# A change to a kernel

A Trainium2 kernel in raw Bass. Each change is traced through the code before it is run; then its result is given, and at the end why.

## The inputs

From the reference program:

~~~python
kernel_name = 'mk_xattn_ffn_d2_seqx_r4_9ff374'
~~~

The reference program's inputs, by name, type and shape:

~~~text
x: float32 [2, 512, 1024]
ctx_4096: float32 [2, 1024, 1024]
mask_BxSxS2_ff0: float32 [2, 512, 1024]
L0_xattn_x1_scale: float32 [1]
L0_xattn_x1_zp: float32 [1]
L0_xattn_x2_scale: float32 [1]
L0_xattn_x2_zp: float32 [1]
L0_ffn_W: float32 [1024, 1024]
L0_ffn_b: float32 [1024]
L0_ffn_A: float32 [8, 16, 1024]
L0_ffn_B: float32 [8, 1024, 16]
L0_ffn_router_W: float32 [8, 1024]
L0_ffn_router_b: float32 [8]
L1_xattn_wq: float32 [1024, 4096]
L1_xattn_wk: float32 [1024, 1024]
L1_xattn_wv: float32 [1024, 1024]
L1_xattn_wo: float32 [4096, 1024]
L1_ffn_W_up: float32 [1024, 1024]
L1_ffn_gate_w: float32 [4, 1024]
L1_ffn_expert_bias: float32 [4]
L1_ffn_lora_A: float32 [4, 8, 1024]
L1_ffn_lora_B: float32 [4, 1024, 8]
~~~

## The kernel

This version passes the check below. Parts that the changes do not touch are left out, as marked.

~~~python
from contextlib import ExitStack
import concourse.bass as bass
from concourse import mybir
F32 = mybir.dt.float32
F32R = mybir.dt.float32r
BF16 = mybir.dt.bfloat16
F16 = mybir.dt.float16
I32 = mybir.dt.int32
ALU = mybir.AluOpType
ACT = mybir.ActivationFunctionType
AX = mybir.AxisListType.X
MAGIC = 12582912.0
EPS = 1e-5
LOWEST = -3.4028234663852886e38
class Signal:
    def __init__(self, nc, ctx, name, order, step=1):
        self.sem = ctx.enter_context(nc.semaphore(name))
        self.step = step
        self.value = {key: (n + 1) * step for n, key in enumerate(order)}
        self.last = len(order) * step
# ... lines 21 to 24 left out
def f32(ap):
    return ap.bitcast(F32)
def mm3(e, dst, lh, ll, rh, rl, start, stop):
    e.matmul(dst, ll, rh, start=start, stop=False)
    e.matmul(dst, lh, rl, start=False, stop=False)
    return e.matmul(dst, lh, rh, start=False, stop=stop)
# ... lines 31 to 77 left out
UP_ON_DVE = [2, 3]
UP_LOAD_AT = {(62, 0): 0, (62, 1): 1, (62, 2): 2, (62, 3): 3, (63, 0): 4, (63, 3): 5, (64, 0): 6, (64, 1): 7}
def build_in(nc, ctx, A, out):
    def alloc(stack, name, shape, dt=F32):
        return stack.enter_context(nc.sbuf_tensor(name, shape, dt))
    def signal(name, order, step=1):
        return Signal(nc, ctx, name, list(order), step)
    ps = ctx.enter_context(nc.psum_tensor("ps", [128, 8, 512], F32))
# ... lines 86 to 90 left out
    def bank(b):
        return ps[:, b, :]
    def pair(b):
        return fl(ps[:, b:b + 2, :])
    identf = alloc(ctx, "identf", [128, 128])
# ... lines 96 to 100 left out
    one = ExitStack()
# ... lines 102 to 129 left out
    two = ExitStack()
# ... lines 131 to 149 left out
    vsb = alloc(two, "vsb", [128, 16, 128], F16)
    wol = alloc(two, "wol", [128, 2, 2, 512], F32R)
    ua = alloc(two, "ua", [128, 512])
    ta = alloc(two, "ta", [128, 512])
    two.close()
    at_cosq = ExitStack()
    alloc(at_cosq, "pad_cosq", [128, 68 * 256])
    raw3c = alloc(at_cosq, "raw3c", [128, 1024])
    at_cosq.close()
    at_ua = ExitStack()
    alloc(at_ua, "pad_ua", [128, 186 * 256])
    raw3b = alloc(at_ua, "raw3b", [128, 1024])
    at_ua.close()
    three = ExitStack()
    upb = alloc(three, "upb", [128, 1, 2, 1024], F32R)
    ag_raw = alloc(three, "ag_raw", [128, 288])
    ag = alloc(three, "ag", [128, 8, 2, 36], F32R)
    alloc(three, "pad0", [128, 160])
    raw3a = alloc(three, "raw3a", [128, 1024])
    alloc(three, "pad2", [128, 1024])
    upc = alloc(three, "upc", [128, 1, 2, 1024], F32R)
    alloc(three, "pad3", [128, 2048])
    upd = alloc(three, "upd", [128, 1, 2, 1024], F32R)
    h4 = alloc(three, "h4", [128, 2, 1024])
    x3 = alloc(three, "x3", [128, 3, 1024])
    lbr = alloc(three, "lbr", [128, 1024])
    h4h = alloc(three, "h4h", [128, 2, 8, 128], F32R)
# ... lines 177 to 191 stand in the diff
    def turned(H):
        return pT[:, 1 - H % 2, :, :]
    def h2(k, hl):
        return h2s[:, :, hl, k, :]
    def x_tile(i):
        return x_lo[:, i, :] if i < 4 else x_hi[:, i - 4, :]
    def slot(c, hl):
        s = c % 9
        if s == 6:
            return spare[:, hl, :]
        return slots[:, s if s < 6 else s - 1, hl, :]
    def vhl(o, hl):
        return vhl_sb[:, o, hl, :]
    def temp(key):
        t = TEMP[key]
        return tmp[:, t, :] if t < 3 else (cosk if t == 3 else sink)[:, :]
    def split_dst(key, hl):
        n = int(key[1:])
        if key[0] == "c":
            return slot(n, hl)
        return (wl if hl else wh)[:, n % 2, :]
    def raw_src(key):
        n = int(key[1:])
        if key[0] == "x":
            return A["ctx"][n // 8, n % 8]
        if key[0] == "c":
            return A["ctxT"][n // 8, n % 8] if n < 16 else A["W"][n - 16]
# ... lines 219 to 291 left out
    t_z = signal("t_z", range(8))
    t_l3 = signal("t_l3", [(i, nh) for i in range(8) for nh in range(2)])
# ... lines 294 to 317 left out
    v_xa = signal("v_xa", [(q, i) for q in range(2, 66) for i in range(4)])
# ... lines 319 to 321 left out
    v_z = signal("v_z", range(8))
    v_zl = signal("v_zl", range(8))
    v_y = signal("v_y", [(i, nh) for i in range(8) for nh in range(2)])
    v_lbz = signal("v_lbz", ["lbr"])
    v_zz = signal("v_zz", ["zs"])
# ... lines 327 to 340 left out
    a_up = signal("a_up", range(8))
    a_ag = signal("a_ag", ["ag"])
    a_lb = signal("a_lb", ["lb"])
    a_h4 = signal("a_h4", range(8))
    a_g = signal("a_g", range(8))
    a_z = signal("a_z", range(8))
# ... lines 347 to 354 left out
    p_up = signal("p_up", [k for k in range(8) if k not in UP_ON_DVE])
    p_ag = signal("p_ag", ["ag"])
    p_lb = signal("p_lb", ["lb"])
    d_raw = [signal(f"d_raw{r}", [k for k in RAW_ORDER if RAW_SLOT[k] == r], 16) for r in range(3)]
    d_const = {n: signal(f"d_{n}", [n], 16) for n in ("cosk", "sink", "identf", "identb", "onesb", "scal", "bias", "rw",
                                                      "rb", "cosq", "sinq", "ag", "lb", "eb")}
    d_x = [signal(f"d_x{i}", ["load", "store"] if i > 3 else ["load"], 16) for i in range(8)]
# ... lines 362 to 374 left out
    d_y = [[signal(f"d_y{sl}{nh}", [i for i in range(8) if i % 2 == sl], 16) for nh in range(2)] for sl in range(2)]
# ... lines 376 to 382 left out
    def up_done(e, k):
        if k in UP_ON_DVE:
            e.wait_ge(v_up.sem, v_up[k])
        else:
            e.wait_ge(p_up.sem, p_up[k])
    def weights_split(e):
        e.wait_ge(p_lo.sem, p_lo.last)
        e.wait_ge(v_lo.sem, v_lo.last)
    def sync_program(e):
# ... lines 392 to 396 left out
        def load(name, dst):
            e.dma_start(dst, A[name]).then_inc(d_const[name].sem, 16)
# ... lines 399 to 409 left out
        load("cosk", cosk[:, :])
        load("sink", sink[:, :])
        load("scal", scal[:, 0:4])
# ... lines 413 to 417 left out
        load("identf", identf[:, :])
        load("identb", identb[:, :])
        load("onesb", onesb[:, :])
        for group in steps():
# ... lines 422 to 453 left out
            if s == 55:
                e.wait_ge(v_l0.sem, v_l0[1, 7, 1])
                e.dma_start(ctab[:, :], A["bias"]).then_inc(d_const["bias"].sem, 16)
                load("rw", small[:, 64:128])
                load("rb", small[:, 40:56])
# ... lines 459 to 471 left out
        def store_x2(i):
            e.wait_ge(v_x2.sem, v_x2[i, 1])
            e.dma_start(x2_d[i], x_tile(i)).then_inc(d_x[i].sem, 16)
        def store_h(tile):
            b, i = tile // 4, tile % 4
            for j in range(2):
                e.wait_ge(v_klo.sem, v_klo[tile, j])
                e.dma_start(h_d[b, :, i, j, :, :], f32(khl[:, j, :, :])).then_inc(d_khl[j].sem, 16)
# ... lines 480 to 505 left out
            e.dma_start(mask[:, i, :], A["mask"][b * 4 + i]).then_inc(d_m[i].sem, 16)
        def load_x3(i):
            e.wait_ge(d_xs[i % 4].sem, d_xs[i % 4][i // 4])
            if i >= 3:
                e.wait_ge(v_y.sem, v_y[i - 3, 1])
            e.dma_start(x3[:, i % 3, :], x3_d[i]).then_inc(d_x3[i % 3].sem, 16)
        def load_up(k):
            if k > 2:
                up_done(e, UP_BEFORE[k])
            elif k == 0:
                e.wait_ge(p_wlo.sem, p_wlo[W_AT["o", 62, 1]])
            elif k == 1:
                e.wait_ge(p_qlo.sem, p_qlo.last)
            else:
                e.wait_ge(v_qr.sem, v_qr.last)
            e.dma_start(raw3(k), A["up"][k]).then_inc(d_r3[UP_SLOT[k]].sem, 16)
        e.wait_ge(t_kv.sem, t_kv[63])
        weights_split(e)
        for n in range(4):
            load_w(("q", n))
        for i in range(4):
            store_h(i)
        e.wait_ge(t_lt.sem, t_lt[1])
        e.wait_ge(t_fm.sem, t_fm[5, 1])
        load_h(0, 0)
        load_h(0, 1)
        e.wait_ge(t_htr.sem, t_htr["h", 3])
# ... lines 533 to 547 stand in the diff
            e.wait_ge(d_vhl[o].sem, d_vhl[o].last)
        load("cosq", cosq[:, :])
        load("sinq", sinq[:, :])
        load_k(0)
        load_mask(0, 0)
        store_h(6)
        load_v(0)
        store_x2(7)
        store_h(7)
        for i in range(1, 4):
            load_mask(0, i)
        e.wait_ge(t_htr.sem, t_htr.last)
        turn_p(0)
        for p in range(66):
            if p % 4 == 0:
                load_k(p // 4 + 1)
            if 2 * p + 6 < 128:
                load_w(("q", 2 * p + 6))
            if has_wo(p + 1) and p < 62:
                load_w(("o", p + 1, 0))
                load_w(("o", p + 1, 1))
# ... lines 569 to 575 stand in the diff
                    for o in range(2):
                        e.wait_ge(d_khl[o].sem, d_khl[o].last)
                if 4 * p + w + 1 < 256:
                    turn_p(4 * p + w + 1)
                if 61 <= p <= 63 and w == 2:
                    load_w(("o", p + 2, 0))
                    load_w(("o", p + 2, 1))
                if w == 0 and 1 <= p <= 64 and (p - 1) % 4 == 3:
                    load_v((p - 1) // 4 + 1)
                if p == 29:
                    e.wait_ge(t_q.sem, t_q[31, w])
                    load_h(1, w)
                if (p, w) in UP_LOAD_AT:
                    load_up(UP_LOAD_AT[p, w])
                for i in ([w + 2] if w < 2 and p == 31 else [w - 2] if w >= 2 and p == 30 else []):
                    e.wait_ge(v_max.sem, v_max[124 + i])
                    load_mask(1, i)
                if p == 63 and w == 2:
                    load_x3(1)
                    load_x3(2)
                if has_wo(p) and p % 32 == 1 and p > 1:
                    b = p // 32 - 1
                    e.wait_ge(v_xa.sem, v_xa[p, w])
                    e.dma_start(x3_d[4 * b + w], xa[:, w, :]).then_inc(d_xs[w].sem, 16)
                    if b == 0:
                        e.wait_ge(d_xs[w].sem, d_xs[w][0])
                        e.dma_start(xa[:, w, :], x2_d[4 + w]).then_inc(d_xa[w].sem, 16)
            if p == 62:
                e.wait_ge(t_q.sem, t_q.last)
# ... lines 605 to 611 stand in the diff
        for i in range(8):
            for nh in range(2):
                e.wait_ge(v_y.sem, v_y[i, nh])
                e.dma_start(out[i, :, nh * 512:nh * 512 + 512], y[:, i % 2, nh * 512:nh * 512 + 512]).then_inc(
                    d_y[i % 2][nh].sem, 16)
            if i + 3 < 8:
                load_x3(i + 3)
        for sl in range(2):
            for nh in range(2):
                e.wait_ge(d_y[sl][nh].sem, d_y[sl][nh].last)
    def tensor_program(e):
        def kv_products(group):
            b = group[0] // 32
            for k, s in group_order(group):
                c = 8 * b + k
                if len(group) > 1 and s == group[0]:
                    e.wait_ge(a_hi.sem, a_hi[f"c{c}"])
                    lo_done(e, f"c{c}")
                n, half = s // 2, s % 2
                if k == 0 and half == 0:
                    e.wait_ge(a_hi.sem, a_hi[f"w{n}"])
                    lo_done(e, f"w{n}")
                if k == 0 and s >= 5:
                    if s - 5 in KS:
                        e.wait_ge(v_kr.sem, v_kr[s - 5])
                    else:
                        e.wait_ge(v_klo.sem, v_klo[s - 5])
                m = mm3(e, bank(KV_BANKS[s % 5]), wh[:, n % 2, k * 128:k * 128 + 128], wl[:, n % 2, k * 128:k * 128 + 128],
# ... lines 640 to 643 left out
        def a_turn(tile):
# ... lines 645 to 651 left out
            pb = bank(7).bitcast(BF16)
# ... lines 653 to 655 left out
        def l0_product(b):
# ... lines 657 to 662 left out
            for nh in range(2):
                for k in range(8):
                    m = e.matmul(bank(4 + nh), onesb[:, :], bq[:, k, nh * 512:nh * 512 + 512], start=k == 0, stop=k == 7)
                m.then_inc(t_l0.sem, 1)
            for n in range(8):
# ... lines 668 to 672 left out
                for k in range(8):
                    m = e.matmul(bank(L0_BANKS[n % 3]), a1T[:, k, i * 128:i * 128 + 128], bq[:, k, nh * 512:nh * 512 + 512],
                                 start=k == 0, stop=k == 7)
                m.then_inc(t_l0.sem, 1)
        def turn_tile(key, bk):
            e.wait_ge(v_h.sem, v_h[key])
            for j in range(8):
                m = e.transpose(ps[:, bk + j // 4, j % 4 * 128:j % 4 * 128 + 128], temp(key)[:, j * 128:j * 128 + 128],
                                identf[:, :])
            m.then_inc(t_htr.sem, 1)
        def ffn_turn(tile):
            if 0 < tile < 4 or tile > 4:
                e.wait_ge(v_h2.sem, v_h2[tile - 1])
            elif tile == 0:
                e.wait_ge(d_const["identf"].sem, 16)
# ... lines 688 to 698 left out
        def router_end(b):
# ... lines 700 to 706 left out
            for k in range(8):
                m = e.matmul(ps[:, 7 - b, 0:8], temp(("r", b))[:, k * 128:k * 128 + 128], small[:, 64 + k * 8:72 + k * 8],
# ... lines 709 to 719 left out
        def lora_t(b):
# ... lines 721 to 726 left out
            for k in range(8):
                m = mm3(e, bank(7), wh[:, 0, k * 128:k * 128 + 128], wl[:, 0, k * 128:k * 128 + 128], h2(k, 0),
                        h2(k, 1), k == 0, k == 7)
            m.then_inc(t_lt.sem, 1)
        def ffn_main(tile, k, nh, bk):
            i = tile % 4
            m = mm3(e, bank(bk), h2s[:, i, 0, k, :], h2s[:, i, 1, k, :],
# ... lines 734 to 747 left out
        def ffn_end(tile):
# ... lines 749 to 754 left out
            for nh in range(2):
                mm3(e, bank(FFN_BANKS[tile][nh]), ts_sb[:, 0, i * 128:i * 128 + 128], ts_sb[:, 1, i * 128:i * 128 + 128],
# ... lines 757 to 807 left out
        def q_part(H, w, bk=5):
# ... lines 809 to 819 left out
            for k in (2 * w, 2 * w + 1):
                sl = (2 * H + k // 4) % 3
                c = k % 4 * 128
                m = mm3(e, bank(bk), wqh[:, sl, c:c + 128], wql[:, sl, c:c + 128], hT(k, 0), hT(k, 1), k == 0, k == 7)
            m.then_inc(t_q.sem, 1)
        def scores(n):
# ... lines 826 to 835 left out
            for nh in range(2):
                m = mm3(e, bank(n % 2 * 2 + nh), qsb[:, o, 0, i * 128:i * 128 + 128], qsb[:, o, 1, i * 128:i * 128 + 128],
                        ksb[:, G % 2, 0, nh * 512:nh * 512 + 512], ksb[:, G % 2, 1, nh * 512:nh * 512 + 512], True, True)
            m.then_inc(t_s.sem, 1)
        def values(H):
# ... lines 841 to 848 left out
            for k in range(8):
                m = mm3(e, bank(4), vsb[:, k, :], vsb[:, 8 + k, :],
                        turned(H)[:, k, :], turned(H)[:, 8 + k, :], k == 0, k == 7)
            m.then_inc(t_av.sem, 1)
        def wo_part(q, i):
# ... lines 854 to 861 left out
            elif i < 2:
                e.wait_ge(v_xa.sem, v_xa[q - 1, i + 2])
            else:
                e.wait_ge(v_xa.sem, v_xa[q, i - 2])
            for hd in range(2):
                o = (2 * j + hd) % 3
                m = mm3(e, bank(6 + i % 2), osb[:, o, 0, i * 128:i * 128 + 128], osb[:, o, 1, i * 128:i * 128 + 128],
                        woh[:, nh, hd, :], wol[:, nh, hd, :], hd == 0, hd == 1)
            m.then_inc(t_wo.sem, 1)
        def turn3(i):
            sl = i % 2
            e.wait_ge(v_h4.sem, v_h4[i])
            if i == 0:
                e.wait_ge(v_max.sem, v_max.last)
            else:
                e.wait_ge(v_h4l.sem, v_h4l[i - 1])
            for j in range(8):
                m = e.transpose(ps[:, 2 + j // 4, j % 4 * 128:j % 4 * 128 + 128], h4[:, sl, j * 128:j * 128 + 128],
                                identf[:, :])
            m.then_inc(t_h4.sem, 1)
        def gate(i):
            sl = i % 2
            e.wait_ge(v_h4l.sem, v_h4l[i])
            if i == 0:
                e.wait_ge(p_ag.sem, p_ag["ag"])
                e.wait_ge(v_qr.sem, v_qr.last)
            else:
                e.wait_ge(v_g.sem, v_g[i - 1, 0])
            if i == 2:
                e.wait_ge(v_xa.sem, v_xa.last)
            bk = gate_bank(i)
            for k in range(8):
                e.matmul(ps[:, bk, 0:72], h4h[:, sl, k, :], ag[:, k, :, :].rearrange("p a b -> p (a b)"), start=k == 0,
                         stop=False)
                m = e.matmul(ps[:, bk, 0:36], h4l[:, sl, k, :], ag[:, k, 0, :], start=False, stop=k == 7)
            m.then_inc(t_g.sem, 1)
        def main3(i, k, nh, bk):
            sl = i % 2
            if i == 0 and nh == 0:
                up_done(e, k)
            if k == 0 and nh == 0:
                e.wait_ge(v_h4l.sem, v_h4l[i])
            if k == 0:
                if i > 1:
                    e.wait_ge(v_y.sem, v_y[i - 2, nh])
                elif i == 0:
                    e.wait_ge(v_max.sem, v_max.last)
                elif nh == 0:
                    e.wait_ge(v_olo.sem, v_olo.last)
                else:
# ... lines 912 to 917 stand in the diff
        e.wait_ge(v_rt.sem, v_rt[1, 3])
        for w in range(4):
            q_part(1, w, 6)
        h_turn(7)
        for n in range(3):
            scores(n)
            if n:
                q_part(2, 2 * n - 2)
                q_part(2, 2 * n - 1)
        for p in range(66):
            for w in range(4):
                if (p, w) == (64, 0):
                    turn3(0)
                if VALUES_AT.get(p) == w:
                    values(p - 1)
                if (p, w) == (64, 0):
                    for k in range(4):
                        main3(0, k, 0, 0)
                    turn3(1)
                if 1 <= p < 62:
                    q_part(p + 2, w, 6 if p == 1 else 5)
                if w:
                    wo_part(p, w)
                if p == 65 and w in (1, 3):
                    gate(w // 2)
                if 4 * p + w + 3 < 256:
                    scores(4 * p + w + 3)
                if w == 0:
                    wo_part(p, 0)
                if w == 2 and p == 65:
                    for k in range(4, 8):
                        main3(0, k, 0, 0)
            if p == 63:
                values(62)
        for i in range(8):
            sl = i % 2
# ... lines 954 to 977 stand in the diff
        def split_lo(key):
            e.wait_ge(a_hi.sem, a_hi[key])
            tt(split_dst(key, 1), raw[:, RAW_SLOT[key], :], f32(split_dst(key, 0)), ALU.subtract).then_inc(v_lo.sem, 1)
        def rope(src, cos, sin, u, t):
            tt(u, src, cos, ALU.mult)
            tt(t[0:64], src[64:128], sin[64:128], ALU.mult)
            return tt(t[64:128], src[0:64], sin[0:64], ALU.mult)
        def layernorm(key, x, dst):
            n = LN_AT[key]
            c = sm[:, n % 4, :]
            e.bn_stats(c[:, 0:6], x[:, 0:512])
            e.bn_stats(c[:, 6:12], x[:, 512:1024]).then_inc(v_ln.sem, 1)
            e.wait_ge(v_ln.sem, v_ln[n, 0])
            e.bn_aggr(c[:, 12:14], c[:, 0:12]).then_inc(v_ln.sem, 1)
            e.wait_ge(v_ln.sem, v_ln[n, 1])
            e.tensor_scalar(c[:, 14:15], c[:, 13:14], EPS, None, ALU.add).then_inc(v_ln.sem, 1)
            e.wait_ge(a_sqrt.sem, a_sqrt[n])
            e.reciprocal(c[:, 16:17], c[:, 15:16]).then_inc(v_ln.sem, 1)
            e.wait_ge(v_ln.sem, v_ln[n, 3])
            e.tensor_scalar(c[:, 17:18], c[:, 16:17], c[:, 16:17], c[:, 14:15], ALU.mult, ALU.mult).then_inc(v_ln.sem, 1)
            e.wait_ge(v_ln.sem, v_ln[n, 4])
            e.tensor_scalar(c[:, 18:19], c[:, 17:18], -0.5, 1.5, ALU.mult, ALU.add).then_inc(v_ln.sem, 1)
            e.wait_ge(v_ln.sem, v_ln[n, 5])
            e.tensor_scalar(c[:, 19:20], c[:, 18:19], c[:, 16:17], None, ALU.mult).then_inc(v_ln.sem, 1)
            e.wait_ge(v_ln.sem, v_ln[n, 6])
            return e.tensor_scalar(dst, x, c[:, 12:13], c[:, 19:20], ALU.subtract, ALU.mult)
        def quantise(key, q, src, rs, z, dst):
            e.tensor_scalar(q, src, scal[:, rs:rs + 1], scal[:, z:z + 1], ALU.mult, ALU.add).then_inc(v_q.sem, 1)
# ... lines 1006 to 1010 left out
        def kv_end(s):
# ... lines 1012 to 1022 left out
            rope(bank(KV_BANKS[s % 5]), cosk[:, cs], sink[:, cs], u_sb[:, o, :], t_sb[:, :]).then_inc(v_kr.sem, 1)
        def v_scale(s):
            G, o = s // 4, s % 2
            c = vsc[:, 16:24]
            e.reduce_max(c[:, o:o + 1], bank(KV_BANKS[s % 5]), AX, apply_absolute_value=True).then_inc(v_sc.sem, 1)
# ... lines 1028 to 1035 left out
            e.tensor_scalar(c[:, 4:5], c[:, 3:4], 2.0 ** -14, None, ALU.mult).then_inc(v_sc.sem, 1)
            e.wait_ge(v_sc.sem, v_sc[G, 4])
            e.tensor_scalar(vsc[:, G:G + 1], c[:, 4:5], 2.0 ** -15, None, ALU.mult).then_inc(v_sc.sem, 1)
            e.reciprocal(c[:, 5:6], c[:, 4:5]).then_inc(v_sc.sem, 1)
        def v_end(s):
            e.wait_ge(a_vh.sem, a_vh[s])
            e.scalar_tensor_tensor(out=vhl(s % 2, 1), in0=bank(KV_BANKS[s % 5]), scalar=vsc[:, 21:22], in1=vhl(s % 2, 0),
                                   op0=ALU.mult, op1=ALU.subtract).then_inc(v_klo.sem, 1)
        def x_norm(tile):
            e.wait_ge(d_x[tile].sem, d_x[tile]["load"])
# ... lines 1046 to 1059 left out
        def l0_end(b):
            rows = R[:, 4 * b:4 * b + 4]
            e.wait_ge(a_rs.sem, a_rs[4 * b + 3])
            e.tensor_scalar(rows, rows, scal[:, 7:8], None, ALU.mult).then_inc(v_rows.sem, 1)
            for nh in range(2):
                e.wait_ge(t_l0.sem, t_l0[b, "c", nh])
                e.tensor_scalar(ctab[:, nh * 512:nh * 512 + 512], bank(4 + nh), scal[:, 6:7], scal[:, 9:10], ALU.mult,
                                ALU.add).then_inc(v_ctab.sem, 1)
            for n in range(8):
# ... lines 1069 to 1076 left out
                e.scalar_tensor_tensor(out=q, in0=bank(L0_BANKS[n % 3]), scalar=R[:, tile:tile + 1],
                                       in1=ctab[:, nh * 512:nh * 512 + 512], op0=ALU.add, op1=ALU.add).then_inc(v_l0.sem, 1)
                e.wait_ge(v_l0.sem, v_l0[b, n, 0])
                e.scalar_tensor_tensor(out=xs, in0=q, scalar=scal[:, 8:9], in1=xs, op0=ALU.mult,
# ... lines 1081 to 1087 left out
        def ffn_lo(tile):
            bk, i = 4 if tile < 4 else 6, tile % 4
            e.wait_ge(a_h2.sem, a_h2[tile])
            tt(h2s[:, i, 1, :, :], pair(bk).rearrange("p (k t) -> p k t", k=8), f32(h2s[:, i, 0, :, :]),
               ALU.subtract).then_inc(v_h2.sem, 1)
# ... lines 1093 to 1103 left out
        def router(b):
# ... lines 1105 to 1110 left out
            e.tensor_copy(temp(("r", b)).rearrange("p (k m) -> p k m", k=8),
                          small[:, 8:16].unsqueeze(2).broadcast_to([128, 8, 128])).then_inc(v_rt.sem, 1)
        def router_end(b):
            e.wait_ge(t_rt.sem, t_rt[b])
            e.scalar_tensor_tensor(out=small[:, 16:24], in0=ps[:, 7 - b, 0:8], scalar=1.0 / 332.0, in1=small[:, 40:48],
                                   op0=ALU.mult, op1=ALU.add).then_inc(v_rt.sem, 1)
# ... lines 1117 to 1119 left out
            e.tensor_scalar(small[:, 33:34], small[:, 32:33], -1.0, None, ALU.mult).then_inc(v_rt.sem, 1)
            e.wait_ge(a_rt.sem, a_rt[b])
            e.reciprocal(small[:, 35:36], small[:, 34:35])
            e.tensor_tensor_reduce(out=small[:, 56:64], in0=small[:, 24:32], in1=small[:, 48:56], scale=2.0, scalar=0.0,
                                   op0=ALU.mult, op1=ALU.add, accum_out=small[:, 36:37]).then_inc(v_rt.sem, 1)
            e.wait_ge(v_rt.sem, v_rt[b, 6])
            e.tensor_scalar(small[:, 37 + b:38 + b], small[:, 36:37], small[:, 35:36], None, ALU.mult).then_inc(v_rt.sem, 1)
        def lora_scale(b):
# ... lines 1128 to 1131 left out
            e.tensor_scalar(u_sb[:, 0, :], bank(7), small[:, 37 + b:38 + b], None, ALU.mult).then_inc(v_ts.sem, 1)
            e.wait_ge(a_ts.sem, a_ts[b])
            tt(ts_sb[:, 1, :], u_sb[:, 0, :], f32(ts_sb[:, 0, :]), ALU.subtract).then_inc(v_tl.sem, 1)
        def ffn_add(tile):
            x = x_tile(tile)
            for nh in range(2):
# ... lines 1138 to 1141 left out
                tt(xs, bank(FFN_BANKS[tile][nh]), xs, ALU.add).then_inc(v_x2.sem, 1)
# ... lines 1143 to 1149 left out
        def h_lo(tile):
            for j in range(2):
                e.wait_ge(a_khi.sem, a_khi[tile, j])
                tt(khl[:, j, 1, :], bank(4 + j), f32(khl[:, j, 0, :]), ALU.subtract).then_inc(v_klo.sem, 1)
# ... lines 1154 to 1156 left out
        e.tensor_scalar(scal[:, 6:7], scal[:, 1:2], -1.0, 128.0, ALU.mult, ALU.add)
        e.tensor_scalar(scal[:, 7:8], scal[:, 3:4], -1.0, 128.0, ALU.mult, ALU.add)
        e.reciprocal(scal[:, 4:5], scal[:, 0:1])
        e.reciprocal(scal[:, 5:6], scal[:, 2:3])
        tt(scal[:, 8:9], scal[:, 0:1], scal[:, 2:3], ALU.mult).then_inc(v_scal.sem, 1)
        e.wait_ge(v_scal.sem, v_scal[0])
        e.tensor_scalar(scal[:, 9:10], scal[:, 6:7], scal[:, 7:8], 1024.0, ALU.mult, ALU.mult).then_inc(v_scal.sem, 1)
# ... lines 1164 to 1264 left out
        def q_end(H, bk=5):
            e.wait_ge(t_q.sem, t_q[H, 3])
            if H == 0:
                e.wait_ge(d_const["cosq"].sem, 16)
                e.wait_ge(d_const["sinq"].sem, 16)
                e.wait_ge(t_fl.sem, t_fl.last)
            else:
                e.wait_ge(p_qlo.sem, p_qlo[H - 1])
            rope(bank(bk), cosq[:, :], sinq[:, :], ua[:, :], ta[:, :]).then_inc(v_qr.sem, 1)
        def scores_max(n):
# ... lines 1275 to 1282 left out
            e.tensor_scalar(c[:, 4 + i:5 + i], c[:, i:i + 1], -1.0, None, ALU.mult).then_inc(v_nmax.sem, 1)
        def row_scale(n):
# ... lines 1285 to 1289 left out
            e.tensor_scalar(c[:, 16 + i:17 + i], c[:, 12 + i:13 + i], 32768.0, None, ALU.mult).then_inc(v_rs.sem, 1)
        def p_lo(n):
            i, r = n % 4, n % 3
            e.wait_ge(a_ph.sem, a_ph[n])
            e.scalar_tensor_tensor(out=pp[:, r, 1024:2048], in0=psb[:, r, :], scalar=st[:, n // 4 % 4, 16 + i:17 + i],
                                   in1=pp[:, r, 0:1024], op0=ALU.mult, op1=ALU.subtract).then_inc(v_pl.sem, 1)
        def o_lo(H):
            e.wait_ge(a_o.sem, a_o[H])
            e.scalar_tensor_tensor(out=osb[:, H % 3, 1, :], in0=bank(4), scalar=vsc[:, H // 4:H // 4 + 1],
                                   in1=f32(osb[:, H % 3, 0, :]), op0=ALU.mult, op1=ALU.subtract).then_inc(v_olo.sem, 1)
        def wo_add(q, i):
# ... lines 1301 to 1307 left out
            tt(xs, bank(6 + i % 2), xs, ALU.add).then_inc(v_xa.sem, 1)
        def norm3(i):
            e.wait_ge(d_x3[i % 3].sem, d_x3[i % 3][i])
            if i > 1:
                e.wait_ge(t_h4.sem, t_h4[i - 2])
            layernorm(("y", i), x3[:, i % 3, :], h4[:, i % 2, :]).then_inc(v_h4.sem, 1)
        def h4_lo(i):
            e.wait_ge(a_h4.sem, a_h4[i])
            tt(h4l[:, i % 2, :, :], pair(2).rearrange("p (k t) -> p k t", k=8), f32(h4h[:, i % 2, :, :]),
               ALU.subtract).then_inc(v_h4l.sem, 1)
        def gate(i):
            g = g_sb[:, i % 2, :]
            e.wait_ge(a_g.sem, a_g[i])
            tt(g[:, 32:68], ps[:, gate_bank(i), 0:36], g[:, 68:104], ALU.add).then_inc(v_g.sem, 1)
            if i == 0:
                e.wait_ge(d_const["eb"].sem, 16)
                e.wait_ge(v_zz.sem, v_zz["zs"])
            e.wait_ge(v_g.sem, v_g[i, 0])
            tt(g[:, 0:4], g[:, 64:68], eb[:, 0:4], ALU.add).then_inc(v_g.sem, 1)
            e.wait_ge(v_g.sem, v_g[i, 1])
            e.reduce_max(g[:, 4:5], g[:, 0:4], AX).then_inc(v_g.sem, 1)
            e.wait_ge(v_g.sem, v_g[i, 2])
            e.tensor_scalar(g[:, 8:12], g[:, 0:4], g[:, 4:5], None, ALU.is_equal).then_inc(v_g.sem, 1)
            e.wait_ge(v_g.sem, v_g[i, 3])
            e.tensor_tensor_scan(g[:, 12:16], eb[:, 4:8], g[:, 8:12], 0.0, ALU.mult, ALU.add).then_inc(v_g.sem, 1)
            e.wait_ge(v_g.sem, v_g[i, 4])
            e.scalar_tensor_tensor(out=g[:, 16:20], in0=g[:, 12:16], scalar=1.0, in1=g[:, 8:12], op0=ALU.is_equal,
                                   op1=ALU.mult).then_inc(v_g.sem, 1)
# ... lines 1336 to 1343 stand in the diff
        h_lo(7)
        row_scale(0)
        scores_max(1)
        p_lo(0)
        row_scale(1)
        scores_max(2)
        for p in range(66):
            for w in range(4):
                n = 4 * p + w
                if p == 63 and w:
                    wo_add(p, w)
                if n + 1 < 256:
                    p_lo(n + 1)
                if n + 2 < 256:
                    row_scale(n + 2)
                if p == 64 and w == 0:
                    h4_lo(0)
                    norm3(1)
                if VALUES_AT.get(p) == w:
                    o_lo(p - 1)
                if p == 64 and w == 1:
                    h4_lo(1)
                if w and p != 63:
                    wo_add(p, w)
                if p == 65 and w in (1, 3):
                    gate(w // 2)
                if n + 3 < 256:
                    scores_max(n + 3)
                if w == 0:
                    wo_add(p, 0)
                if (p, w) == (0, 0):
                    q_end(2)
            if 1 <= p < 62:
                q_end(p + 2, 6 if p == 1 else 5)
            if p == 63:
                e.wait_ge(t_s.sem, t_s.last)
                e.wait_ge(v_max.sem, v_max.last)
                norm3(0)
                o_lo(62)
                for k in UP_ON_DVE:
                    e.wait_ge(a_up.sem, a_up[k])
                    tt(up(k, 1), raw3(k), f32(up(k, 0)), ALU.subtract).then_inc(v_up.sem, 1)
                e.memset(lbr[:, :], 0.0).then_inc(v_lbz.sem, 1)
            if p == 64:
                e.wait_ge(t_av.sem, t_av.last)
                e.memset(zs[:, :, :], 0.0).then_inc(v_zz.sem, 1)
        for i in range(8):
            sl = i % 2
            bks = [[0, 1], [4, 5]][i % 2]
            if 1 <= i < 7:
# ... lines 1394 to 1400 stand in the diff
                e.wait_ge(t_l3.sem, t_l3[i, nh])
                if i > 1:
                    e.wait_ge(d_y[sl][nh].sem, d_y[sl][nh][i - 2])
                tt(y[:, sl, nh * 512:nh * 512 + 512], bank(bks[nh]), x3[:, i % 3, nh * 512:nh * 512 + 512],
                   ALU.add).then_inc(v_y.sem, 1)
    def scalar_program(e):
        def split_hi(key):
            n, r = int(key[1:]), RAW_SLOT[key]
            e.wait_ge(d_raw[r].sem, d_raw[r][key])
            if key[0] == "w" and n > 1:
                e.wait_ge(t_kv.sem, t_kv[2 * (n - 2) + 1])
            if key[0] == "c" and n > 8:
                e.wait_ge(t_kv.sem, t_kv[(31, n - 9) if n < 16 else 31 if n == 16 else (63, n - 17)])
            e.copy(split_dst(key, 0), raw[:, r, :]).then_inc(a_hi.sem, 1)
        def kv_end(s):
            o = s % 2
            if s in KS:
                e.wait_ge(p_ku.sem, p_ku[s])
                if s > 3:
                    e.wait_ge(d_khl[o].sem, d_khl[o][s - 4])
                e.copy(khl[:, o, 0, :], u_sb[:, o, :]).then_inc(a_khi.sem, 1)
            elif o == 1:
                e.wait_ge(v_sc.sem, v_sc[s // 4, 6])
                for r in (s - 1, s):
                    if r > 3:
                        e.wait_ge(d_vhl[r % 2].sem, d_vhl[r % 2][r - 4])
                    e.activation(vhl(r % 2, 0), bank(KV_BANKS[r % 5]), ACT.Copy, scale=vsc[:, 21:22]).then_inc(a_vh.sem, 1)
# ... lines 1428 to 1436 left out
        def a_end(tile):
# ... lines 1438 to 1441 left out
            e.copy(a1T[:, :, i * 128:i * 128 + 128],
                   bank(7).bitcast(BF16).rearrange("p (k t) -> p k t", k=8)).then_inc(a_a1T.sem, 1)
        def ffn_hi(tile):
            bk, i = 4 if tile < 4 else 6, tile % 4
            e.wait_ge(t_htr.sem, t_htr["f", tile])
            if tile == 0:
                e.wait_ge(t_l0.sem, t_l0.last)
            elif tile > 3:
                e.wait_ge(t_fm.sem, t_fm[tile - 4, 1])
            e.copy(h2s[:, i, 0, :, :], pair(bk).rearrange("p (k t) -> p k t", k=8)).then_inc(a_h2.sem, 1)
# ... lines 1452 to 1455 left out
        def lora_hi(b):
# ... lines 1457 to 1459 left out
            else:
                for o in range(2):
                    e.wait_ge(d_vhl[o].sem, d_vhl[o].last)
            e.copy(ts_sb[:, 0, :], u_sb[:, 0, :]).then_inc(a_ts.sem, 1)
        def h_hi(tile):
            e.wait_ge(t_htr.sem, t_htr["h", tile])
            for j in range(2):
                e.wait_ge(d_khl[j].sem, d_khl[j][("h", tile - 1) if tile else 62 + j])
                e.copy(khl[:, j, 0, :], bank(4 + j)).then_inc(a_khi.sem, 1)
# ... lines 1469 to 1519 left out
        def split_w(key):
# ... lines 1521 to 1533 left out
            e.copy(w_dst(key, 0), araw[:, W_SLOT[n], :]).then_inc(a_whi.sem, 1)
# ... lines 1535 to 1561 left out
        def q_hi(H):
# ... lines 1563 to 1565 left out
            e.copy(qsb[:, H % 2, 0, :], ua[:, :]).then_inc(a_qhi.sem, 1)
# ... lines 1567 to 1578 left out
        def o_hi(H):
# ... lines 1580 to 1583 left out
            e.activation(osb[:, H % 3, 0, :], bank(4), ACT.Copy, scale=vsc[:, H // 4:H // 4 + 1]).then_inc(a_o.sem, 1)
        def h4_hi(i):
# ... lines 1586 to 1588 left out
            if i > 1:
                e.wait_ge(t_l3.sem, t_l3[i - 2, 1])
            e.copy(h4h[:, i % 2, :, :], pair(2).rearrange("p (k t) -> p k t", k=8)).then_inc(a_h4.sem, 1)
        def gate_copy(i):
            e.wait_ge(t_g.sem, t_g[i])
            if i > 1:
                e.wait_ge(v_z.sem, v_z[i - 2])
            e.copy(g_sb[:, i % 2, 68:104], ps[:, gate_bank(i), 36:72]).then_inc(a_g.sem, 1)
# ... lines 1597 to 1607 left out
        for p in range(66):
            if p == 64:
                h4_hi(0)
            for w in range(4):
# ... lines 1612 to 1620 left out
                if (p == 0 and w < 2) or 1 <= p <= 60 or (61 <= p <= 63 and w < 2):
                    split_w(next(splits))
                if n + 3 < 256:
                    exp(n + 3)
                if (p, w) in UP_AT:
                    k = UP_AT[p, w]
                    e.wait_ge(d_r3[UP_SLOT[k]].sem, d_r3[UP_SLOT[k]][k])
                    if k < 5:
                        e.wait_ge(t_q.sem, t_q.last)
                    elif k == 5:
                        e.wait_ge(t_s.sem, t_s[239])
                    else:
                        e.wait_ge(t_av.sem, t_av[62])
                    e.copy(up(k, 0), raw3(k)).then_inc(a_up.sem, 1)
                if p == 65 and w in (1, 3):
                    gate_copy(w // 2)
                if (p, w) == (0, 1):
                    q_hi(2)
            if 1 <= p < 62:
                q_hi(p + 2)
            if p == 63:
                root(("y", 0))
                o_hi(62)
                split_w(next(splits))
                split_w(next(splits))
                e.wait_ge(d_const["ag"].sem, 16)
                e.copy(ag[:, :, 0, :], ag_raw[:, :].rearrange("p (k m) -> p k m", k=8)).then_inc(a_ag.sem, 1)
# ... lines 1648 to 1654 stand in the diff
                h4_hi(i + 1)
# ... lines 1656 to 1662 stand in the diff
        def split_lo(key):
            e.wait_ge(a_hi.sem, a_hi[key])
            e.tensor_tensor(split_dst(key, 1), raw[:, RAW_SLOT[key], :], f32(split_dst(key, 0)),
                            ALU.subtract).then_inc(p_lo.sem, 1)
        def kv_end(s):
            if s not in KS:
                return
            u = u_sb[:, s % 2, :]
            e.wait_ge(v_kr.sem, v_kr[s])
            e.tensor_tensor(u, u, t_sb[:, :], ALU.add).then_inc(p_ku.sem, 1)
            e.wait_ge(a_khi.sem, a_khi[s])
            e.tensor_tensor(khl[:, s % 2, 1, :], u, f32(khl[:, s % 2, 0, :]), ALU.subtract).then_inc(p_klo.sem, 1)
        def bias(tile):
            x = x_tile(tile)
            e.wait_ge(v_h.sem, v_h["f", tile])
            if tile == 0:
                e.wait_ge(d_const["bias"].sem, 16)
            e.tensor_tensor(x, x, ctab[:, :], ALU.add).then_inc(p_xb.sem, 1)
        for group in steps():
            for s in group:
                if s % 4 == 1 and s % 32 > 1 and s < 60:
                    split_lo(f"w{s // 2 + 2}")
                kv_end(s)
                if s in BIAS_AT:
                    bias(BIAS_AT[s])
        bias(4)
        bias(5)
        def split_w(key):
            n = W_AT[key]
            e.wait_ge(a_whi.sem, a_whi[n])
            e.tensor_tensor(w_dst(key, 1), araw[:, W_SLOT[n], :], f32(w_dst(key, 0)), ALU.subtract).then_inc(p_wlo.sem, 1)
        def q_lo(H):
# ... lines 1695 to 1697 left out
            e.tensor_tensor(qsb[:, H % 2, 1, :], ua[:, :], f32(qsb[:, H % 2, 0, :]), ALU.subtract).then_inc(p_qlo.sem, 1)
        bias(6)
        bias(7)
        for n in range(4):
            split_w(("q", n))
        q_lo(0)
        split_w(("q", 4))
        q_lo(1)
        split_w(("q", 5))
        splits = iter(W_ORDER[6:])
        for p in range(66):
            for w in range(4):
                if (p == 0 and w < 2) or 1 <= p <= 60 or (61 <= p <= 63 and w < 2):
                    split_w(next(splits))
                if UP_AT.get((p, w)) in p_up.value:
                    k = UP_AT[p, w]
                    e.wait_ge(a_up.sem, a_up[k])
                    e.tensor_tensor(up(k, 1), raw3(k), f32(up(k, 0)), ALU.subtract).then_inc(p_up.sem, 1)
                if (p, w) == (0, 1):
                    q_lo(2)
            if 1 <= p < 62:
                q_lo(p + 2)
            if p == 63:
                split_w(next(splits))
                split_w(next(splits))
                e.wait_ge(a_ag.sem, a_ag["ag"])
                e.tensor_tensor(ag[:, :, 1, :], ag_raw[:, :].rearrange("p (k m) -> p k m", k=8), f32(ag[:, :, 0, :]),
# ... lines 1725 to 1731 stand in the diff
    block.vector(vector_program)
    block.scalar(scalar_program)
    block.gpsimd(gpsimd_program)
def kernel(**inp):
    import ml_dtypes
    import numpy as np
    import concourse.bacc as bacc
    from concourse.bass_utils import run_bass_kernel_spmd as run
    def c(a):
        return np.ascontiguousarray(a)
    f = {k: np.asarray(v) for k, v in inp.items()}
    ctx = f["ctx_4096"]
    def slices(w, n):
        return c(w.reshape(8, 128, n, 128).transpose(2, 1, 0, 3).reshape(n, 128, 1024))
    def rows(w, m):
        return c(w.reshape(8, 128, m).transpose(1, 0, 2).reshape(128, 8 * m))
    inv = (np.float32(1.0) / (np.float64(10000.0) ** (np.arange(0, 128, 2, dtype=np.float32) / np.float32(128)))
           .astype(np.float32)).astype(np.float32)
    ang = (np.arange(1024, dtype=np.float32)[None, :] * inv[:, None]).astype(np.float32)
    cos, sin = np.cos(ang.astype(np.float64)), np.sin(ang.astype(np.float64))
    root = float(np.sqrt(np.float32(128.0)))
    cosk = np.concatenate([cos, cos], 0).astype(np.float32)
    sink = np.concatenate([sin, -sin], 0).astype(np.float32)
    cosq = (np.concatenate([cos, cos], 0)[:, :512] / root).astype(np.float32)
    sinq = (np.concatenate([sin, -sin], 0)[:, :512] / root).astype(np.float32)
    scal = np.concatenate([f[n].reshape(1) for n in
                           ("L0_xattn_x1_scale", "L0_xattn_x1_zp", "L0_xattn_x2_scale", "L0_xattn_x2_zp")])
    onehot = np.zeros((128, 8), np.float32)
    onehot[np.arange(128), np.arange(128) // 16] = 1
    rb = np.concatenate([np.tile(f["L0_ffn_router_b"][None, :], (128, 1)), onehot], 1)
    eb = np.concatenate([np.tile(f["L1_ffn_expert_bias"][None, :], (128, 1)), np.ones((128, 4), np.float32)], 1)
    arrays = {
        "identf": np.eye(128, dtype=np.float32),
        "identb": np.eye(128).astype(ml_dtypes.bfloat16),
        "onesb": np.ones((128, 128), ml_dtypes.bfloat16),
        "x": f["x"].reshape(8, 128, 1024),
        "ctx": ctx.reshape(2, 8, 128, 1024),
        "ctxT": ctx.transpose(0, 2, 1).reshape(2, 8, 128, 1024),
        "mask": f["mask_BxSxS2_ff0"].reshape(8, 128, 1024),
        "scal": np.tile(scal[None, :], (128, 1)),
        "cosk": cosk, "sink": sink, "cosq": cosq, "sinq": sinq,
        "wk": slices(f["L1_xattn_wk"], 8), "wv": slices(f["L1_xattn_wv"], 8), "wq": slices(f["L1_xattn_wq"], 32),
        "wo": f["L1_xattn_wo"].reshape(32, 128, 1024),
        "W": f["L0_ffn_W"].T.reshape(8, 128, 1024),
        "bias": np.tile(f["L0_ffn_b"][None, :], (128, 1)),
        "loraA": rows(f["L0_ffn_A"].reshape(128, 1024).T, 128),
        "loraB": f["L0_ffn_B"].transpose(0, 2, 1).reshape(128, 1024),
        "rw": rows(f["L0_ffn_router_W"].T, 8),
# ... lines 1780 to 1786 stand in the diff
    aps = {k[3:]: nc.dram_tensor(k, v.shape, mybir.dt.from_np(v.dtype), kind="ExternalInput").ap()
           for k, v in arrays.items()}
    o = nc.dram_tensor("out_0", (8, 128, 1024), F32, kind="ExternalOutput").ap()
    build(nc, aps, o)
    r = run(nc, [arrays], core_ids=[0])
    return r.results[0]["out_0"].reshape(2, 512, 1024)
~~~

## The check

Each version is built for the chip and then run in the instruction-level simulator with its race detector on. The run must end, and the outputs must be finite and agree with the reference within bounds. A version can fail by a data race, a semaphore race, a deadlock, NaN or inf, wrong values, a read of memory that it has not written, or a refusal by the build. The simulator fills memory that was never written with NaN and refuses most reads of bytes that still belong to an earlier tile. The race detector takes semaphore waits and drains, with what follows from them, as order. Queue order serves between TensorE's matmuls and transposes, except in the row-tile case below; on another engine it does not order a compute instruction's write after an earlier compute instruction's read, whatever the distance. It also counts as data races, when nothing orders them, two engines on one PSUM bank and 32-partition quadrant, reads included; two matmuls from different row tiles of one tiling mode into one bank and quadrant; and two Pool instructions in which different Q7 cores both read or both write the same 16 partitions, the cores being counted from each operand's start partition. A wait on an engine's compute instruction covers its earlier compute instructions. Most reads of SBUF or PSUM bytes last written under another tensor's name are refused, padding included.

## Change 1, to the kernel above

~~~diff
--- before.py
+++ after.py
@@ -177,15 +177,15 @@
     h4l = alloc(three, "h4l", [128, 2, 8, 128], F32R)
     alloc(three, "pad1", [128, 8192])
     upf = alloc(three, "upf", [128, 1, 2, 1024], F32R)
-    lbh = alloc(three, "lbh", [128, 1024], F32R)
-    lbl = alloc(three, "lbl", [128, 1024], F32R)
+    lbs = alloc(three, "lbs", [128, 1024], F32R)
+    alloc(three, "pad7", [128, 1024])
     y = alloc(three, "y", [128, 2, 1024])
     upe = alloc(three, "upe", [128, 2, 2, 1024], F32R)
     alloc(three, "pad6", [128, 512])
     upa = alloc(three, "upa", [128, 2, 2, 1024], F32R)
     zs = alloc(three, "zs", [128, 2, 128])
-    zth = alloc(three, "zth", [128, 2, 128], F32R)
-    ztl = alloc(three, "ztl", [128, 2, 128], F32R)
+    zts = alloc(three, "zts", [128, 2, 128], F32R)
+    alloc(three, "pad8", [128, 256])
     g_sb = alloc(three, "g_sb", [128, 2, 104])
     eb = alloc(three, "eb", [128, 8])
     three.close()
@@ -533,15 +533,15 @@
         load_h(0, 3)
         store_x2(4)
         store_x2(5)
-        store_h(4)
-        store_x2(6)
-        store_h(5)
         e.wait_ge(v_h.sem, v_h["h", 5])
         for i in (4, 5):
             e.wait_ge(d_x[i].sem, d_x[i]["store"])
         load_h(0, 2)
         for n in range(4, 6):
             load_w(("q", n))
+        store_h(4)
+        store_x2(6)
+        store_h(5)
         e.wait_ge(t_fl.sem, t_fl.last)
         for o in range(2):
             e.wait_ge(d_khl[o].sem, d_khl[o][62 + o])
@@ -569,7 +569,7 @@
             if 2 * p + 7 < 128:
                 load_w(("q", 2 * p + 7))
             for w in range(4):
-                if (p, w) == (63, 2):
+                if (p, w) == (63, 1):
                     e.wait_ge(v_max.sem, v_max[255])
                     load_x3(0)
                 if (p, w) == (0, 3):
@@ -605,7 +605,7 @@
                 load("ag", ag_raw[:, :])
             if p == 63:
                 e.wait_ge(v_lbz.sem, v_lbz["lbr"])
-                load("lb", lbr[0:32, :])
+                load("lb", lbr[0:96, :])
             if p == 64:
                 e.wait_ge(t_av.sem, t_av.last)
                 load("eb", eb[:, :])
@@ -912,6 +912,18 @@
                     e.wait_ge(v_g.sem, v_g[1, 0])
             mm3(e, bank(bk), h4h[:, sl, k, :], h4l[:, sl, k, :], up(k, 0)[:, nh * 512:nh * 512 + 512],
                 up(k, 1)[:, nh * 512:nh * 512 + 512], k == 0, False)
+        def z_turn(i):
+            e.wait_ge(v_z.sem, v_z[i])
+            if i:
+                e.wait_ge(v_zl.sem, v_zl[i - 1])
+            else:
+                e.wait_ge(v_xa.sem, v_xa.last)
+            e.transpose(ps[:, 6, 0:128], zs[:, i % 2, :], identf[:, :]).then_inc(t_z.sem, 1)
+        def low_rank(i, nh, bk):
+            if i == 0 and nh == 0:
+                e.wait_ge(p_lb.sem, p_lb["lb"])
+            e.wait_ge(v_zl.sem, v_zl[i])
+            e.matmul(bank(bk), zts[:, i % 2, :], lbs[:, nh * 512:nh * 512 + 512], start=False, stop=True).then_inc(t_l3.sem, 1)
         e.wait_ge(v_h2.sem, v_h2[7])
         for w in range(4):
             q_part(0, w, 7)
@@ -954,24 +966,21 @@
             bks = [[0, 1], [4, 5]][i % 2]
             for k in range(8 if i else 0):
                 main3(i, k, 0, bks[0])
+                if i == 7 and k == 3:
+                    z_turn(i)
             if 1 <= i < 7:
                 turn3(i + 1)
-            e.wait_ge(v_z.sem, v_z[i])
-            if i:
-                e.wait_ge(v_zl.sem, v_zl[i - 1])
-            else:
-                e.wait_ge(v_xa.sem, v_xa.last)
-            e.transpose(ps[:, 6, 0:128], zs[:, sl, :], identf[:, :]).then_inc(t_z.sem, 1)
+            if i < 7:
+                z_turn(i)
+            else:
+                low_rank(i, 0, bks[0])
             for k in range(8):
                 main3(i, k, 1, bks[1])
             if 1 <= i < 7:
                 gate(i + 1)
-            e.wait_ge(v_zl.sem, v_zl[i])
-            if i == 0:
-                e.wait_ge(p_lb.sem, p_lb["lb"])
-            for nh in range(2):
-                mm3(e, bank(bks[nh]), zth[:, sl, :], ztl[:, sl, :], lbh[:, nh * 512:nh * 512 + 512],
-                    lbl[:, nh * 512:nh * 512 + 512], False, True).then_inc(t_l3.sem, 1)
+            if i < 7:
+                low_rank(i, 0, bks[0])
+            low_rank(i, 1, bks[1])
     def vector_program(e):
         def tt(dst, a, b, op):
             return e.tensor_tensor(dst, a, b, op)
@@ -1336,8 +1345,9 @@
             e.wait_ge(v_g.sem, v_g[i, 5])
             if i > 1:
                 e.wait_ge(t_z.sem, t_z[i - 2])
-            tt(zs[:, i % 2, 0:32].rearrange("p (e r) -> p e r", e=4), g[:, 32:64].rearrange("p (e r) -> p e r", e=4),
-               g[:, 16:20].unsqueeze(2).broadcast_to([128, 4, 8]), ALU.mult).then_inc(v_z.sem, 1)
+            tt(zs[:, i % 2, 0:96].rearrange("p (t e r) -> p t e r", t=3, e=4),
+               g[:, 32:64].rearrange("p (e r) -> p e r", e=4).unsqueeze(1).broadcast_to([128, 3, 4, 8]),
+               g[:, 16:20].unsqueeze(1).unsqueeze(3).broadcast_to([128, 3, 4, 8]), ALU.mult).then_inc(v_z.sem, 1)
         q_end(0, 7)
         q_end(1, 6)
         scores_max(0)
@@ -1394,7 +1404,7 @@
                 norm3(i + 1)
                 h4_lo(i + 1)
             e.wait_ge(a_z.sem, a_z[i])
-            tt(ztl[:, sl, :], ps[:, 6, 0:128], f32(zth[:, sl, :]), ALU.subtract).then_inc(v_zl.sem, 1)
+            tt(zts[32:64, sl, :], ps[32:64, 6, 0:128], f32(zts[32:64, sl, :]), ALU.subtract).then_inc(v_zl.sem, 1)
             if 1 <= i < 7:
                 gate(i + 1)
             for nh in range(2):
@@ -1648,7 +1658,7 @@
             if p == 64:
                 e.wait_ge(d_const["lb"].sem, 16)
                 e.wait_ge(t_av.sem, t_av.last)
-                e.copy(lbh[:, :], lbr[:, :]).then_inc(a_lb.sem, 1)
+                e.copy(lbs[:, :], lbr[:, :]).then_inc(a_lb.sem, 1)
         for i in range(8):
             if 1 <= i < 7:
                 root(("y", i + 1))
@@ -1656,7 +1666,7 @@
             e.wait_ge(t_z.sem, t_z[i])
             if i > 1:
                 e.wait_ge(t_l3.sem, t_l3[i - 2, 1])
-            e.copy(zth[:, i % 2, :], ps[:, 6, 0:128]).then_inc(a_z.sem, 1)
+            e.copy(zts[:, i % 2, :], ps[:, 6, 0:128]).then_inc(a_z.sem, 1)
             if 1 <= i < 7:
                 gate_copy(i + 1)
     def gpsimd_program(e):
@@ -1725,7 +1735,8 @@
                                 ALU.subtract).then_inc(p_ag.sem, 1)
             if p == 64:
                 e.wait_ge(a_lb.sem, a_lb["lb"])
-                e.tensor_tensor(lbl[:, :], lbr[:, :], f32(lbh[:, :]), ALU.subtract).then_inc(p_lb.sem, 1)
+                e.wait_ge(p_up.sem, p_up.last)
+                e.tensor_tensor(lbs[64:96, :], lbr[64:96, :], f32(lbs[64:96, :]), ALU.subtract).then_inc(p_lb.sem, 1)
     block = ctx.enter_context(nc.Block())
     block.sync(sync_program)
     block.tensor(tensor_program)
@@ -1780,7 +1791,7 @@
         "rb": rb, "eb": eb,
         "up": f["L1_ffn_W_up"].T.reshape(8, 128, 1024),
         "ag": rows(np.concatenate([f["L1_ffn_lora_A"].reshape(32, 1024).T, f["L1_ffn_gate_w"].T], 1), 36),
-        "lb": f["L1_ffn_lora_B"].transpose(0, 2, 1).reshape(32, 1024),
+        "lb": np.tile(f["L1_ffn_lora_B"].transpose(0, 2, 1).reshape(32, 1024), (3, 1)),
     }
     nc = bacc.Bacc("TRN2", target_bir_lowering=False, num_devices=1)
     arrays = {"in_" + k: c(v) for k, v in arrays.items()}
~~~

### Trace

1. Hunks in order.
 - Allocation: `lbh`/`lbl` become `lbs` plus `pad7`; `zth`/`ztl` become `zts` plus `pad8`.
 - Sync: `store_h(4)`, `store_x2(6)`, `store_h(5)` move behind `load_h(0, 2)` and the loads of q4 and q5.
 - Sync: `load_x3(0)` moves from (63, 2) to (63, 1).
 - Sync: the `lb` load fills `lbr[0:96]`.
 - Tensor: new `z_turn` (bank 6, `t_z`) and `low_rank` (one matmul, `t_l3`).
 - Tensor tail: tile 7 turns z after k = 3 and finishes half 0 early.
 - Vector: the gate writes `zs` columns 0:96 as three copies; `v_zl` covers partitions 32:64 only.
 - Scalar: copies go to `lbs` and `zts`.
 - Pool: a wait on `p_up.last`, then a subtraction on partitions 64:96.
 - Host: `lb` is tiled three times.

2. Layout. `lbs` 1024 + `pad7` 1024 equals `lbh` + `lbl`; `zts` 256 + `pad8` 256 equals `zth` + `ztl`. Later addresses stay. Scalar writes all 128 partitions of both new tensors before any read, and neither pad is read. Closed.

3. Does one matmul replace three? After the transpose, partitions 0:32, 32:64 and 64:96 each hold z, and 96:128 hold zeros from the `zs` memset. Scalar rounds all of them; DVE turns 32:64 into z minus its rounding. `lbs` holds B's high part in 0:64 and, after Pool, its low part in 64:96; 96:128 are zero from the `lbr` memset. The contraction gives zh·Bh + zl·Bh + zh·Bl, the same terms as `mm3`. Column t*32 + e*8 + r matches row t*32 + e*8 + r of the tiled host array. Host 96 rows match `lbr[0:96, :]`. The values agree.

4. Is the gate operand legal? Output and inputs are [128, 3, 4, 8]. The selector `g[:, 16:20].unsqueeze(1).unsqueeze(3)` becomes [128, 1, 4, 1] and broadcasts with free steps 0, 1, 0. That is three free dimensions; the Trainium skill's scalar-operand page describes the tensor-tensor layout as three 3-D patterns, and the SBUF page has the partitions carried by a separate channel count. It fits. A step of 0 occurs only in sources. `zs` reuse waits `t_z[i - 2]`.

5. The in-place subtractions. DVE's `zts[32:64]` takes one PSUM and one SBUF tensor, both from partition 32, and writes the element that it reads. It waits `a_z[i]`. Scalar overwrote that slot only after `t_l3[i - 2, 1]`, the slot's last matmul. PE reads after `v_zl[i]`, which follows `a_z[i]`. Pool reads and writes SBUF only and waits `a_lb`; PE waits `p_lb["lb"]` at (0, 0), before the first matmul that reads `lbs`. No unordered pair here.

6. Pool's partition cores. With cores counted from the operand's start, 64:96 is served by cores 0 and 1, whereas a full-height `up` subtraction serves it with cores 4 and 5. Is that unordered? `e.wait_ge(p_up.sem, p_up.last)` orders it behind all six Pool `up` splits and Pool's earlier work. Could it wait on a split that comes later on Pool itself? The last split, k = 7, is loaded at (64, 1); `UP_AT` is left out. A k = 7 entry at p = 64 makes the wait safe; one at p = 65 would hang Pool. What is printed: k = 6 and 7 wait, besides their loads, only `t_av[62]`, issued at the end of p = 63, and PE needs k = 7 at (65, 2). Both fit p = 64, but this is not proved.

7. Tail on PE, trip i = 1: eight half-0 products in bank 4, `turn3(2)`, `z_turn(1)`, half 1 in bank 5, `gate(2)`, `low_rank(1, 0)`, `low_rank(1, 1)`. This is the former order with a shorter end. Trip 0 uses banks 0 and 1; its half-0 products came earlier.
 Trip 7: after k = 3, `z_turn(7)` waits `v_z[7]`. DVE's gate(7) runs in DVE's trip 6 after `v_zl[6]` and before the `t_l3[6, ...]` waits. It needs PE's gate(7) and Scalar's copy, both in trip 6. `v_zl[6]` follows `a_z[6]`, so both readers of bank 6 are done.
 Then `low_rank(7, 0)` waits `v_zl[7]`: Scalar needs `t_z[7]` and `t_l3[5, 1]`; DVE reaches trip 7 after `t_l3[6, 1]`. All precede on PE. No cycle.

8. Accumulation. `low_rank` uses `start=False` on bank 4 or 5, started by `main3` with k = 0. The transpose in the middle of trip 7 clears bits only in bank 6, since the PSUM page limits the clear to the bank written. `t_l3` increments remain (0,0), (0,1), …, (7,0), (7,1), as its order says. DVE reads bank 4 for `y(7, 0)` after `t_l3[7, 0]` while PE writes bank 5: different banks.

9. `load_x3(0)` at (63, 1). It still waits `v_max[255]`. DVE issues that at n = 252, which is (63, 0), after `p_lo(253)` and `row_scale(254)`. Sync has by then issued `turn_p(253)`; only `turn_p(254)` follows. Does `scores(255)` need that turn? PE issues it at (63, 0), and the value products before it end with head 61, turns 244 to 247. The `pp` ring has three slots, so work on 253 needs turn 250. No cycle is visible.
 Is the destination free? The old place also followed `turn_p(254)`. The guard names the last `scores_max`, and DVE waits `v_max.last` before the memset of the adjacent `lbr`. `x3` plus `lbr` is 4096 words a partition, the size of four mask tiles, which suits that guard. The aliased allocation itself is left out.

10. The moved stores. The new order is store_x2(4), store_x2(5), `v_h["h", 5]`, d_x of 4 and 5, `load_h(0, 2)`, q4, q5, then store_h(4). Can `v_h["h", 5]` need store_h(4)? Scalar's `h_hi(5)` waits for `d_khl` of tile 4, but it follows the transpose of h5, which follows `v_h["h", 5]`. So that wait can be met first. `load_h(0, 2)` keeps the explicit waits that release x tiles 4 and 5.
 Do q4 and q5 hang? Four loads stood before store_h(0), so with four `araw` slots q4 and q5 wait for the splits of q0 and q1. Those go to `wqh` slots 0 and 1 and need no `q_part`; only q3, back in slot 0, does. Pool's `bias(7)` before them needs f7, which precedes the FFN end of batch 1. The remaining risk is Scalar's place for the q0 and q1 splits relative to `h_hi(5)`: if later, a cycle forms. Those lines are left out, and `load_w`'s too.
 Later, `h_hi(5)` needs store_h(4), and PE's `q_part(0)` needs `load_h(0, 2)`; sync issues both without needing either.

11. Weighing. No printed line produces a race, an illegal operand or a wrong term. The riskiest new access is Pool's 64:96 subtraction, ordered by the `p_up.last` wait. Two possible hangs rest on unseen tables and orders: k = 7's position on Pool, and the q4/q5 loads ahead of store_h(4). The forecast is a pass, with deadlock as the main alternative.

Verdict before the run: it passes the check (chance of passing: 71 in 100).

### Result

The version passed the check. It also gave the right result on a Trainium2 chip.

## Why change 1 passed

A near version failed with a data race:

~~~text
RaceCondition: Serialization hazard (Pool instruction with Q7 core 4 reading SBUF partitions 64-79 then Pool instruction with Q7 core 0 reading SBUF partitions 64-79): the earlier instruction is Pool instruction #481 and engine Pool is only synchronized with Pool instructions through #479 when the current instruction issues; two Q7 cores both reading, or both writing, the same 16 SBUF partitions at the same time can corrupt data and hang the Pool engine (seen on trn2 hardware). Make the Pool engine wait for the earlier instruction's completion before it issues the current one.
Earlier instruction:
[cut]
~~~

From that version to this one:

~~~diff
--- before.py
+++ after.py
@@ -1736,4 +1736,5 @@
             if p == 64:
                 e.wait_ge(a_lb.sem, a_lb["lb"])
+                e.wait_ge(p_up.sem, p_up.last)
                 e.tensor_tensor(lbs[64:96, :], lbr[64:96, :], f32(lbs[64:96, :]), ALU.subtract).then_inc(p_lb.sem, 1)
     block = ctx.enter_context(nc.Block())
~~~

Pool's last operation, `e.tensor_tensor(lbs[64:96, :], lbr[64:96, :], ...)`, starts at partition 64. The settled rule counts Q7 cores from the operand's start, so core 0 serves partitions 64-79. A full-height Pool operation, such as the subtraction into `up(k, 1)`, serves those partitions with core 4.

The GPSIMD page says that consecutive Pool instructions are no barrier between cores, so queue order alone does not keep core 4's share of one instruction apart from core 0's share of the next. `e.wait_ge(a_lb.sem, a_lb["lb"])` orders Scalar's copy; by the message, it leaves Pool's instruction #481 uncovered.

The added `e.wait_ge(p_up.sem, p_up.last)` waits for the sixth Pool `up` split, since `UP_ON_DVE` takes k = 2 and 3; a wait on a compute instruction covers the earlier compute instructions on its engine.

Without that line the near version met "Q7 core 4 reading SBUF partitions 64-79 then Pool instruction with Q7 core 0", with Pool synchronised only through #479 while #481 was the earlier instruction. #481 is likely the last `up` split; the message does not name it. The wait does not hang, so the last split stands before it on Pool.

The single product is sound: the rows of `zts` and `lbs` give zh·Bh, zl·Bh and zh·Bl, with zeros in 96:128.

The trace in hindsight. The forecast was right. Step 6 decided it: it named cores 0 and 1 against 4 and 5 and the wait that separates them. Step 9 is false in "only `turn_p(254)` follows": the load precedes the turn at (63, 1), so `turn_p(254)` and, at w = 2, `turn_p(255)` both follow. Its conclusion stands. Step 8 is too narrow in "on bank 4 or 5": `bks` gives those banks to odd trips only, and on even trips `low_rank` accumulates in banks 0 and 1. Its conclusion stands too, since `main3` with k = 0 starts those banks as well.

Steps 6, 9 and 10 rested partly on left-out lines: `UP_AT`, the aliased allocation, and `load_w` with Scalar's order. The passing run settles that k = 7 is split before Pool's wait and that q4 and q5 ahead of `store_h(4)` make no cycle. Neither suspected hang is present in this version.

To carry over. When a Pool operation on a partition slice that starts above 0 replaces a full-height one, compare its cores, counted from the slice's start, with those of the preceding Pool operations, and check that Pool waits on the completion of any that serves the same 16 partitions with another core.
